# A change to a kernel

A Trainium2 kernel in Tile for eight cores. Each change is traced through the code before it is run; then its result is given, and at the end why.

## The inputs

From the reference program:

~~~python
kernel_name = 'mk_seq_preln_d1_jaxref_r8_46ca5b'
~~~

The reference program's inputs, by name, type and shape, before any split over the cores:

~~~text
L0_attn_x: bfloat16 [8, 512, 128]
L0_attn_Wk: bfloat16 [128, 128]
L0_attn_bk: bfloat16 [128]
L0_attn_Wv: bfloat16 [128, 512]
L0_attn_bv: bfloat16 [512]
L0_attn_Wf: bfloat16 [512, 128]
L0_attn_bf: bfloat16 [128]
L0_ffn_w_q: bfloat16 [128, 512]
L0_ffn_w_k: bfloat16 [128, 512]
L0_ffn_w_gate: bfloat16 [128, 64]
L0_ffn_value_experts: bfloat16 [8, 8, 128, 64]
L0_ffn_output_experts: bfloat16 [8, 8, 64, 128]
~~~

## The kernel

This version passes the check below.

~~~python
from concourse import mybir
F32 = mybir.dt.float32
BF = mybir.dt.bfloat16
HF = mybir.dt.float16
ALU = mybir.AluOpType
ACT = mybir.ActivationFunctionType
AX = mybir.AxisListType
def input_shard_spec():
    return {"L0_attn_x": (("core_a", "core_b", "hbm"), None, None)}
class Plan:
    HOP = 0.19
    def __init__(self, slots):
        self.busy = {e: [] for e in "ADG"}
        self.pe = 0.0
        self.work = {}
        self.slots = {k: [0.0] * n for k, n in slots.items()}
        self.ev = {}
        self.streams = []
    def when(self, *names):
        return max((self.ev.get(n, INF) for n in names), default=0.0)
    def peek(self, eng, cost, after):
        t = after
        for a, b in self.busy[eng]:
            if t + cost <= a:
                break
            t = max(t, b)
        return t
    def op(self, eng, cost, after):
        t = self.peek(eng, cost, after)
        self.busy[eng].append((t, t + cost))
        self.busy[eng].sort()
        return t + cost + self.HOP
    def chain(self, after, *ops):
        for eng, cost in ops:
            after = self.op(eng, cost, after)
        return after
    def rush(self, after, *ops):
        for eng, cost in ops:
            self.op(eng, cost, after)
            after += 0.25 + cost + self.HOP
        return after
    def best(self, after, lean=0.0, **cost):
        e = min(cost, key=lambda e: self.peek(e, cost[e], after) + cost[e] - (lean if e == "G" else 0.0))
        return e, self.op(e, cost[e], after)
    def take(self, tag):
        self.slots[tag].remove(min(self.slots[tag]))
    def give(self, tag, t):
        self.slots[tag].append(t)
    def add(self, prio, gen):
        self.streams.append([prio, gen, next(gen)])
    def start_of(self, req):
        t = max(req[0]() if callable(req[0]) else req[0], self.pe)
        need = {}
        for tag in req[2]:
            need[tag] = need.get(tag, 0) + 1
        for tag, n in need.items():
            have = sorted(self.slots[tag])
            t = max(t, have[n - 1] if len(have) >= n else INF)
        return t
    def run_pe(self, t, cost):
        while cost > 1e-9:
            w = int((t + 8.7) // 3.413)
            slow = 1.6 if w > 4 and self.work.get(w - 1, 0.0) < 1.57 else 1.0
            part = min(cost, ((w + 1) * 3.413 - 8.7 - t) / slow + 1e-6)
            self.work[w] = self.work.get(w, 0.0) + part
            t += part * slow
            cost -= part
        return t
    def run(self):
        while self.streams:
            at = [(self.start_of(x[2]), x[0]() if callable(x[0]) else x[0], i) for i, x in enumerate(self.streams)]
            first = min(at)[0]
            assert first < INF, "no stream can go on"
            t, _, i = min((a for a in at if a[0] <= first + 0.03), key=lambda a: a[1])
            x = self.streams[i]
            for tag in x[2][2]:
                self.take(tag)
            self.pe = self.run_pe(t, x[2][1])
            try:
                x[2] = x[1].send(self.pe + self.HOP)
            except StopIteration:
                del self.streams[i]
INF = float("inf")
PRIO = {
    "pre": [0, -1, 0.5, 0.5],
    "scores1": 1,
    "values1": 2,
    "post1": [0, 0, 0, 0],
    "qk2": [2.4, 2.4, 2.4, 2.4],
    "values2": [2.5, 2.5, 2.5, 2.5],
    "scores2": [2.45, 2.45, 2.45, 2.45],
    "attend2": [3, 3, 3, 3],
    "out2": [3.1, 3.1, 3.1, 3.1],
}
GELU = {1: [0, 1], 2: [2], 3: [3]}
RS_MIN, RS_MAX = 1e-30, 1e25
def kernel(tc, ins, outs):
    nc = tc.nc
    out = outs[0]
    x_d = ins["L0_attn_x"]
    NT = 4
    gdram = [nc.dram_tensor(f"gate_rows{t}", [64, 128], BF) for t in range(NT)]
    from contextlib import ExitStack
    with ExitStack() as es:
        cst = es.enter_context(tc.sbuf_pool(name="cst", bufs=1))
        per = es.enter_context(tc.sbuf_pool(name="per", bufs=1))
        gp = es.enter_context(tc.sbuf_pool(name="gp", bufs=4))
        g1p = es.enter_context(tc.sbuf_pool(name="g1p", bufs=1))
        wk = es.enter_context(tc.sbuf_pool(name="wk", bufs=2))
        pp = es.enter_context(tc.sbuf_pool(name="pp", bufs=6))
        p2p = es.enter_context(tc.sbuf_pool(name="p2p", bufs=10))
        yp = es.enter_context(tc.sbuf_pool(name="yp", bufs=3))
        ps_sc = es.enter_context(tc.psum_pool(name="ps_sc", bufs=2))
        ps_py = es.enter_context(tc.psum_pool(name="ps_py", bufs=3))
        ps_a1 = es.enter_context(tc.psum_pool(name="ps_a1", bufs=3))
        warm_in = cst.tile([128, 512], BF, name="warm_in")
        nc.gpsimd.memset(warm_in[:].bitcast(F32), 0.0)
        def warm(n):
            wt = ps_sc.tile([128, 512], F32, name="warm", tag="sc")
            for _ in range(n):
                nc.tensor.matmul(wt[:], warm_in[:, 0:128], warm_in[:], start=True, stop=True)
        xb = cst.tile([128, NT, 128], BF, name="xb")
        nc.sync.dma_start(out=xb[:, 0, :], in_=x_d[0, 0:128, :])
        nc.sync.dma_start(out=xb[:, 1:NT, :], in_=x_d[0, 128:512, :].rearrange("(t p) d -> p t d", p=128))
        Wk = cst.tile([128, 128], BF, name="Wk")
        nc.scalar.dma_start(out=Wk[:], in_=ins["L0_attn_Wk"][:, :])
        Wv = cst.tile([128, 512], BF, name="Wv")
        nc.sync.dma_start(out=Wv[:], in_=ins["L0_attn_Wv"][:, :])
        bias = cst.tile([128, 768], BF, name="bias")
        nc.gpsimd.memset(bias[:], 0.0)
        nc.scalar.dma_start(out=bias[0:1, 0:128], in_=ins["L0_attn_bk"][:].unsqueeze(0))
        nc.scalar.dma_start(out=bias[0:1, 128:640], in_=ins["L0_attn_bv"][:].unsqueeze(0))
        nc.scalar.dma_start(out=bias[0:1, 640:768], in_=ins["L0_attn_bf"][:].unsqueeze(0))
        e0 = cst.tile([128, 128], BF, name="e0")
        nc.vector.memset(e0[:], 0.0)
        nc.vector.memset(e0[0:1, :], 1.0)
        Wf = cst.tile([128, 4, 128], BF, name="Wf")
        Wf32 = cst.tile([128, 4, 128], F32, name="Wf32")
        Wg = cst.tile([128, 64], BF, name="Wg")
        nc.sync.dma_start(out=Wg[:], in_=ins["L0_ffn_w_gate"][:, :])
        nc.sync.dma_start(out=Wf[:], in_=ins["L0_attn_Wf"][:, :].rearrange("(c p) d -> p c d", p=128))
        Wq2 = cst.tile([128, 512], BF, name="Wq2")
        nc.sync.dma_start(out=Wq2[:], in_=ins["L0_ffn_w_q"][:, :])
        Wk2 = cst.tile([128, 512], BF, name="Wk2")
        nc.sync.dma_start(out=Wk2[:], in_=ins["L0_ffn_w_k"][:, :])
        VE = cst.tile([128, 8, 8, 64], BF, name="VE")
        for e in range(8):
            nc.sync.dma_start(out=VE[:, :, e, :], in_=ins["L0_ffn_value_experts"][e, :, :, :].rearrange("h d k -> d h k"))
        OE = cst.tile([128, 4, 8, 128], BF, name="OE")
        for h in range(8):
            nc.sync.dma_start(
                out=OE[64 * (h % 2) : 64 * (h % 2) + 64, h // 2, :, :],
                in_=ins["L0_ffn_output_experts"][:, h, :, :].rearrange("e k d -> k e d"),
            )
        ones_f = cst.tile([128, 128], F32, name="ones_f")
        nc.vector.memset(ones_f[:], 1.0)
        id_f = cst.tile([128, 128], F32, name="id_f")
        nc.gpsimd.affine_select(
            out=id_f[:], in_=ones_f[:], pattern=[[-1, 128]], compare_op=ALU.is_equal, fill=0.0, base=0, channel_multiplier=1
        )
        id_h = cst.tile([128, 128], HF, name="id_h")
        nc.vector.tensor_copy(id_h[:], id_f[:])
        id_b = cst.tile([128, 128], BF, name="id_b")
        nc.vector.tensor_copy(id_b[:], id_f[:])
        neg4 = cst.tile([128, 4, 128], BF, name="neg4")
        nc.vector.memset(neg4[:].rearrange("p a q -> p (a q)"), 0.0)
        nc.gpsimd.affine_select(
            out=neg4[:], in_=neg4[:], pattern=[[0, 4], [1, 128]], compare_op=ALU.is_ge, fill=-1e30, base=0, channel_multiplier=-1
        )
        mhalf = cst.tile([128, NT], F32, name="mhalf")
        nc.vector.memset(mhalf[:], -0.5)
        QM = [per.tile([128, 4, 4, 128], HF, name=f"QM{t}") for t in range(NT)]
        qM2 = [per.tile([128, 4, 2, 128], BF, name=f"qM2_{t}") for t in range(NT)]
        zero = cst.tile([128, 256], F32, name="zero")
        nc.vector.memset(zero[:], 0.0)
        nc.vector.memset(QM[0][:].rearrange("p s j q -> p (s j q)").bitcast(F32), 0.0)
        for t in (1, 3):
            nc.scalar.copy(
                QM[t][:].rearrange("p s j q -> p (s j q)").bitcast(F32).rearrange("p (a b) -> p a b", a=4),
                zero[:].unsqueeze(1).to_broadcast([128, 4, 256]),
            )
        KT = per.tile([128, NT, 4, 128], HF, name='KT')
        Qx = [per.tile([128, 16, 4, 8], HF, name=f"Qx{t}") for t in range(NT)]
        Kx = [per.tile([128, 16, 4, 8], HF, name=f"Kx{t}") for t in range(NT)]
        Vh = [per.tile([128, 16, 33], BF, name=f"Vh{t}") for t in range(NT)]
        Vl = [per.tile([128, 16, 32], BF, name=f"Vl{t}") for t in range(NT)]
        V2 = [per.tile([128, 8, 65], BF, name=f"V2_{t}") for t in range(NT)]
        def pads(t):
            nc.gpsimd.memset(Qx[t][:, :, 3, :], 0.0)
            nc.gpsimd.memset(Kx[t][:, :, 3, :], 0.0)
            nc.gpsimd.memset(Vh[t][:, :, 32:33], 1.0)
            nc.gpsimd.memset(V2[t][:, :, 64:65], 1.0)
        kT2 = [per.tile([128, 4, 128], BF, name=f"kT2_{t}") for t in range(NT)]
        x2T_ = [per.tile([128, 2, 128], HF, name=f"x2T{t}") for t in range(NT)]
        gm_ = [per.tile([128, 8, 8], BF, name=f"gm{t}") for t in range(NT)]
        gmB = [None] * NT
        xx1 = [per.tile([128, 128], F32, name=f"xx1_{t}") for t in range(NT)]
        xn = [per.tile([128, 128], F32, name=f"xn{t}") for t in range(NT)]
        own = [per.tile([128, 128], BF, name=f"own{t}") for t in range(NT)]
        every = [per.tile([128, 8, 128], BF, name=f"every{t}") for t in range(NT)]
        late = {}
        def rstd_of(var, n, tag):
            ve = wk.tile([128, n], F32, name=f"ve_{tag}", tag=f"ve_{tag}")
            nc.vector.tensor_scalar(ve[:], var, 1e-5, None, op0=ALU.add)
            r = wk.tile([128, n], F32, name=f"r_{tag}", tag=f"r_{tag}")
            late["r23"] = nc.gpsimd.tensor_tensor(r[:], ve[:], mhalf[:, 0:n], op=ALU.pow)
            return r
        o1 = per.tile([128, NT, 16, 32], F32, name="o1")
        o2 = [per.tile([128, 8, 64], BF, name=f"o2_{t}") for t in range(NT)]
        RS = per.tile([128, NT, 24], F32, name="RS")
        mv1 = per.tile([128, NT, 2], F32, name="mv1")
        SLOTS = {"sc": 2, "a1": 3, "py": 3, "p": 6, "p2": 10}
        pl = Plan(SLOTS)
        safe = False
        def copier(e):
            return {"A": nc.scalar.copy, "D": nc.vector.tensor_copy}[e]
        def mm(n):
            return max(n / 1.95, 25) / 1000 + 0.003
        def ln1(ts):
            for t in ts:
                st = wk.tile([128, 6], F32, name="st", tag="st")
                nc.vector.bn_stats(st[:], xb[:, t, :])
                nc.vector.bn_aggr(mv1[:, t, :], st[:])
            return rstd_of(mv1[:, ts[0] : ts[-1] + 1, 1], len(ts), f"ln1{ts[0]}")
        def prologue(t, r1, t0):
            yield t0, 0.0, []
            pads(t)
            x1 = wk.tile([128, 128], F32, name="x1", tag="x1")
            if t == 1:
                with tc.issue_after(late["kt", 0].ins):
                    nc.vector.tensor_scalar(x1[:], xb[:, t, :], mv1[:, t, 0:1], r1, op0=ALU.subtract, op1=ALU.mult)
            else:
                nc.vector.tensor_scalar(x1[:], xb[:, t, :], mv1[:, t, 0:1], r1, op0=ALU.subtract, op1=ALU.mult)
            qx = Qx[t][:]
            xs = wk.tile([128, 2, 128], HF, name="xs", tag="xs")
            nc.vector.tensor_copy(xs[:, 0, :], x1[:])
            nc.vector.tensor_tensor(xs[:, 1, :], x1[:], xs[:, 0, :], op=ALU.subtract)
            xhv = xs[:, 0, :].rearrange("p (h d) -> p h d", d=8)
            if t:
                pl.op("G", 0.38, t0 + 0.5)
            cp = nc.vector.tensor_copy if t == 0 else nc.gpsimd.tensor_copy
            cp(qx[:, :, 0:2, :], xhv.unsqueeze(2).to_broadcast([128, 16, 2, 8]))
            cp(qx[:, :, 2, :], xs[:, 1, :].rearrange("p (h d) -> p h d", d=8))
            nc.gpsimd.tensor_tensor(xx1[t][:], x1[:], xb[:, t, :], op=ALU.add)
            if t == 0:
                tc.no_sync_barrier()
            tx = pl.chain(t0, ("D", 0.6))
            tq = pl.chain(tx, ("D", 0.23) if t == 0 else ("G", 0.57))
            e = yield tx, 2 * mm(128), ["py"]
            pt = ps_py.tile([128, 2, 128], HF, name="pt", tag="py")
            nc.tensor.transpose(pt[:, 0, :], xs[:, 0, :], id_h[:])
            nc.tensor.transpose(pt[:, 1, :], xs[:, 1, :], id_h[:])
            x1T = wk.tile([128, 2, 128], HF, name="x1T", tag="x1T")
            who, tT = pl.best(e, A=0.264, D=0.2)
            copier(who)(x1T[:], pt[:])
            pl.give("py", tT)
            e = yield max(tq, 0), 4 * mm(128), ["py"]
            qs = qx.rearrange("p (s j) a d -> p s (j a d)", s=4)
            pq = ps_py.tile([128, 4, 128], HF, name="pq", tag="py")
            for s in range(4):
                nc.tensor.transpose(pq[:, s, :], qs[:, s, :], id_h[:])
            if t < 2:
                d = e
                for j in range(4):
                    who, tj = pl.best(e, A=0.478, D=0.331)
                    copier(who)(QM[t][32 * j : 32 * j + 32, :, j, :], pq[32 * j : 32 * j + 32, :, :])
                    d = max(d, tj)
                pl.give("py", d)
                pl.ev["QM", t] = d
            else:
                QT = wk.tile([128, 4, 128], HF, name="QT", tag="QT")
                who, d = pl.best(e, A=0.478, D=0.331)
                copier(who)(QT[:], pq[:])
                pl.give("py", d)
                for j in range(4):
                    nc.sync.dma_start(out=QM[t][32 * j : 32 * j + 32, :, j, :], in_=QT[32 * j : 32 * j + 32, :, :])
                pl.ev["QM", t] = d + 3.0
            e = yield tT, 3 * mm(128), ["py"]
            pk = ps_py.tile([128, 128], F32, name="pk", tag="py")
            nc.tensor.matmul(pk[:], x1T[:, 0, :], Wk[:], start=True, stop=False)
            nc.tensor.matmul(pk[:], x1T[:, 1, :], Wk[:], start=False, stop=False)
            nc.tensor.matmul(pk[:], e0[:], bias[:, 0:128], start=False, stop=True)
            kx = Kx[t][:]
            pkv = pk[:].rearrange("p (h d) -> p h d", d=8)
            nc.vector.tensor_copy(kx[:, :, 0:4:2, :], pkv.unsqueeze(2).to_broadcast([128, 16, 2, 8]))
            late["kx", t] = nc.vector.tensor_tensor(kx[:, :, 1, :], pkv, kx[:, :, 0, :], op=ALU.subtract)
            tk = pl.chain(e, ("D", 0.56))
            pl.give("py", tk)
            pl.ev["kx", t] = tk
            if t == 0:
                warm(5)
            e = yield tk, 4 * mm(128), ["py"]
            ks = kx.rearrange("p (s j) a d -> p s (j a d)", s=4)
            pk2 = ps_py.tile([128, 4, 128], HF, name="pk2", tag="py")
            for s in range(4):
                nc.tensor.transpose(pk2[:, s, :], ks[:, s, :], id_h[:])
            who, d = pl.best(e, A=0.478, D=0.331) if t else ("D", pl.op("D", 0.331, e))
            late["kt", t] = copier(who)(KT[:, t, :, :], pk2[:])
            pl.give("py", d)
            pl.ev["KT", t] = d
            e = yield tT, 3 * mm(512), ["py"]
            pv = ps_py.tile([128, 512], F32, name="pv", tag="py")
            nc.tensor.matmul(pv[:], x1T[:, 0, :], Wv[:], start=True, stop=False)
            nc.tensor.matmul(pv[:], x1T[:, 1, :], Wv[:], start=False, stop=False)
            nc.tensor.matmul(pv[:], e0[:], bias[:, 128:640], start=False, stop=True)
            pvv = pv[:].rearrange("p (h d) -> p h d", d=32)
            nc.scalar.copy(Vh[t][:, :, 0:32], pvv)
            nc.vector.tensor_tensor(Vl[t][:], pvv, Vh[t][:, :, 0:32], op=ALU.subtract)
            d = pl.chain(e, ("A", 0.478), ("D", 0.602))
            pl.give("py", d)
            pl.ev["V", t] = d
        units = []
        for t in range(NT):
            for u in range(2):
                for kb in [t] + list(range(t)):
                    for ss in range(2):
                        units.append((t, u, kb, ss))
        P = {}
        def scores1():
            for n, (t, u, kb, ss) in enumerate(units):
                e = yield (lambda t=t, kb=kb: pl.when(("QM", t), ("KT", kb))), mm(512) * (1 + (kb == t)), ["sc", "p"]
                s_ = 2 * u + ss
                sc = ps_sc.tile([128, 4, 128], F32, name="sc", tag="sc")
                nc.tensor.matmul(sc[:], KT[:, kb, s_, :], QM[t][:, s_, :, :], start=True, stop=kb != t)
                if kb == t:
                    nc.tensor.matmul(sc[:], id_b[:], neg4[:], start=False, stop=True)
                p = pp.tile([128, 4, 128], F32, name="p", tag="p")
                nc.scalar.activation(p[:], sc[:], ACT.Exp)
                x = pl.op("A", 0.478, e)
                pl.give("sc", x)
                hi = p[:].bitcast(BF).rearrange("p h (q two) -> p h q two", two=2)[:, :, :, 1]
                lo = pp.tile([128, 4, 128], BF, name="lo", tag="lo")
                who, d = pl.best(x, D=0.602, G=1.217, lean=0.5)
                (nc.gpsimd if who == "G" else nc.vector).tensor_tensor(lo[:], p[:], hi, op=ALU.subtract)
                P[n] = (hi, lo)
                pl.ev["lo", n] = d
        def values1():
            acc = None
            for n, (t, u, kb, ss) in enumerate(units):
                first = kb == t and ss == 0
                lastkb = kb == (t - 1 if t else 0)
                e = yield (lambda n=n, kb=kb: pl.when(("lo", n), ("V", kb))), 12 * 0.028, ["a1"] if first else []
                hi, lo = P.pop(n)
                if first:
                    acc = ps_a1.tile([128, 8, 33], F32, name="acc", tag="a1")
                for j in range(4):
                    h = 8 * u + 4 * ss + j
                    a = 4 * ss + j
                    nc.tensor.matmul(acc[:, a, :], hi[:, j, :], Vh[kb][:, h, :], start=first and j == 0, stop=False, skip_group_check=True)
                    nc.tensor.matmul(acc[:, a, 0:32], hi[:, j, :], Vl[kb][:, h, :], start=False, stop=False, skip_group_check=True)
                for j in range(4):
                    h = 8 * u + 4 * ss + j
                    a = 4 * ss + j
                    nc.tensor.matmul(acc[:, a, :], lo[:, j, :], Vh[kb][:, h, :], start=False, stop=lastkb, skip_group_check=True)
                pl.give("p", e)
                if lastkb and ss == 1:
                    rs = RS[:, t, 8 * u : 8 * u + 8]
                    nc.vector.reciprocal(rs, acc[:, :, 32])
                    nc.vector.tensor_tensor(
                        o1[:, t, 8 * u : 8 * u + 8, :], acc[:, :, 0:32], rs.unsqueeze(2).to_broadcast([128, 8, 32]), op=ALU.mult
                    )
                    d = pl.chain(e, ("D", 0.45))
                    pl.give("a1", d)
                    if u == 1:
                        pl.ev["o1", t] = d
                        if t in last_of:
                            start_post(last_of[t])
        last_of = GELU
        def start_post(ts):
            n = len(ts)
            g = g1p.tile([128, n, 4, 128], F32, name="g", tag=f"g{n}")
            nc.scalar.activation(
                g[:].rearrange("p t c n -> p (t c n)"), o1[:, ts[0] : ts[-1] + 1, :, :].rearrange("p t h d -> p (t h d)"), ACT.Gelu
            )
            d = pl.op("A", 1.283 + 0.5 * n + 1.283, pl.when(*[("o1", t) for t in ts])) - 1.283
            for i, t in enumerate(ts):
                pl.add(PRIO["post1"][t], post1(t, g[:, i, :, :], d))
        wf_ready = []
        def post1(t, g, t0):
            if not wf_ready:
                wf_ready.append(late["r23"])
                with tc.issue_after(wf_ready[0].ins):
                    nc.gpsimd.tensor_copy(Wf32[:], Wf[:])
            if not safe:
                with tc.issue_after(wf_ready[0].ins):
                    nc.gpsimd.memset(qM2[t][:].rearrange("p c j q -> p (c j q)").bitcast(F32), 0.0)
            e = yield t0, 4 * 0.135, ["py"]
            with tc.high_priority():
                pg = ps_py.tile([128, 4, 128], F32, name="pg", tag="py")
                for c in range(4):
                    nc.tensor.transpose(pg[:, c, :], g[:, c, :], id_f[:])
                gT = wk.tile([128, 4, 128], F32, name="gT", tag="gT")
                who, d = pl.best(e, A=0.478, D=0.598)
                copier(who)(gT[:], pg[:])
                pl.give("py", d)
            e = yield d, 1.0, ["py"]
            with tc.high_priority():
                pw = ps_py.tile([128, 128], F32, name="pw", tag="py")
                nc.tensor.matmul(pw[:], e0[:], bias[:, 640:768], start=True, stop=False)
                for c in range(4):
                    nc.tensor.matmul(pw[:], gT[:, c, :], Wf32[:, c, :], start=False, stop=c == 3)
                nc.vector.tensor_tensor(xn[t][:], pw[:], xx1[t][:], op=ALU.add)
                st = wk.tile([128, 6], F32, name="st2", tag="st")
                nc.vector.bn_stats(st[:], xn[t][:])
                mv = wk.tile([128, 2], F32, name="mv2", tag="mv2")
                nc.vector.bn_aggr(mv[:], st[:])
                r = rstd_of(mv[:, 1:2], 1, "ln2")
                x2 = wk.tile([128, 128], F32, name="x2", tag="x2")
                nc.vector.tensor_scalar(x2[:], xn[t][:], mv[:, 0:1], r[:], op0=ALU.subtract, op1=ALU.mult)
                x2s = wk.tile([128, 2, 128], HF, name="x2s", tag="x2s")
                nc.vector.tensor_copy(x2s[:, 0, :], x2[:])
                nc.vector.tensor_tensor(x2s[:, 1, :], x2[:], x2s[:, 0, :], op=ALU.subtract)
                pl.give("py", pl.op("D", 0.2, e))
                d = pl.rush(e, ("D", 0.75), ("G", 0.5), ("D", 0.7))
            e = yield d, 2 * mm(128), ["py"]
            with tc.high_priority():
                pt = ps_py.tile([128, 2, 128], HF, name="pt2", tag="py")
                nc.tensor.transpose(pt[:, 0, :], x2s[:, 0, :], id_h[:])
                nc.tensor.transpose(pt[:, 1, :], x2s[:, 1, :], id_h[:])
                x2T = x2T_[t]
                who, d = pl.best(e, A=0.264, D=0.2)
                copier(who)(x2T[:], pt[:])
                pl.give("py", d)
                pl.ev["x2T", t] = d
            e = yield d, 2 * mm(64), ["py"]
            with tc.high_priority():
                lg = ps_py.tile([128, 8, 8], F32, name="lg", tag="py")
                lgf = lg[:].rearrange("p h e -> p (h e)")
                nc.tensor.matmul(lgf, x2T[:, 0, :], Wg[:], start=True, stop=False)
                nc.tensor.matmul(lgf, x2T[:, 1, :], Wg[:], start=False, stop=True)
                lmax = wk.tile([128, 8], F32, name="lmax", tag="lmax")
                nc.vector.tensor_reduce(lmax[:], lg[:], axis=AX.X, op=ALU.max)
                th = wk.tile([128, 8], F32, name="th", tag="th")
                nc.scalar.activation(th[:], lmax[:], ACT.Tanh, scale=0.5)
                oh = wk.tile([128, 8, 8], F32, name="oh", tag="oh")
                nc.vector.tensor_tensor(oh[:], lg[:], lmax[:].unsqueeze(2).to_broadcast([128, 8, 8]), op=ALU.is_equal)
                gt = wk.tile([128, 8], F32, name="gt", tag="gt")
                nc.vector.tensor_scalar(gt[:], th[:], 0.5, 0.5, op0=ALU.mult, op1=ALU.add)
                gm = gm_[t]
                nc.vector.tensor_tensor(gm[:], oh[:], gt[:].unsqueeze(2).to_broadcast([128, 8, 8]), op=ALU.mult)
                d = pl.rush(e, ("D", 0.13))
                pl.give("py", d + 0.2)
                d = pl.rush(d, ("A", 0.1), ("D", 0.3))
                pl.ev["gm", t] = d
            e = yield d, mm(128), ["py"]
            with tc.high_priority():
                pgm = ps_py.tile([64, 128], BF, name="pgm", tag="py")
                nc.tensor.transpose(pgm[:], gm[:].rearrange("p h e -> p (h e)"), id_b[:])
                gmT = wk.tile([64, 128], BF, name="gmT", tag="gmT")
                nc.vector.tensor_copy(gmT[:], pgm[:])
                d = pl.op("D", 0.13, e)
                pl.give("py", d)
                nc.sync.dma_start(out=gdram[t][:, :], in_=gmT[:])
                gmB[t] = gp.tile([128, 4, 8, 128], BF, name=f"gmB{t}", tag="gmB")
                for h2 in range(2):
                    src = gdram[t][:, :].rearrange("(hp two e) n -> two hp (e n)", two=2, e=8)[h2, :, :]
                    nc.sync.dma_start(
                        out=gmB[t][64 * h2 : 64 * h2 + 64, :, :, :].rearrange("p hp e n -> p hp (e n)"), in_=src.partition_broadcast(64)
                    )
                pl.ev["gmB", t] = d + 8.5
        def prio(name):
            return lambda: PRIO[name][now.get(name, 0)]
        now = {}
        def qk2():
            for t in range(NT):
                now["qk2"] = t
                x2T = x2T_[t]
                for W in (Wq2, Wk2):
                    e = yield (lambda t=t: pl.when(("x2T", t))), 4 * mm(128), ["py"]
                    pq = ps_py.tile([128, 4, 128], F32, name="pq2", tag="py")
                    for c in range(4):
                        nc.tensor.matmul(pq[:, c, :], W[:, 128 * c : 128 * c + 128], x2T[:, 0, :], start=True, stop=True)
                    if W is Wk2:
                        who, d = pl.best(e, A=0.478, D=0.598)
                        copier(who)(kT2[t][:], pq[:])
                        pl.ev["k2", t] = d
                    else:
                        d = e
                        for j in range(2):
                            who, dj = pl.best(e, A=0.478, D=0.598)
                            copier(who)(qM2[t][64 * j : 64 * j + 64, :, j, :], pq[64 * j : 64 * j + 64, :, :])
                            d = max(d, dj)
                        pl.ev["q2", t] = d
                    pl.give("py", d)
        def values2():
            for t in range(NT):
                now["values2"] = t
                x2T = x2T_[t]
                def gmv(h, t=t):
                    return gm_[t][:, h, :].unsqueeze(1).to_broadcast([128, 64, 8])
                va = None
                G = [None, None]
                tG = [0.0, 0.0]
                vend = 0.0
                for step in ("Y0", "Y1", "Y2", "Y3", "Y4", "Y5", "V0", "Y6", "Y7", "V1"):
                    h = int(step[1])
                    if step[0] == "Y":
                        e = yield (lambda t=t: pl.when(("gm", t))), mm(512), ["py"]
                        if h % 4 == 0:
                            G[h // 4] = wk.tile([128, 4, 64, 8], BF, name="G", tag="G")
                        py = ps_py.tile([128, 64, 8], F32, name="py", tag="py")
                        nc.tensor.matmul(py[:], x2T[:, 0, :], VE[:, h, :, :].rearrange("p e k -> p k e"), start=True, stop=True)
                        Gh = G[h // 4][:, h % 4, :, :]
                        direct = pl.peek("D", 0.602, e) + 0.602
                        ta = pl.peek("A", 0.478, e) + 0.478 + pl.HOP
                        via = min(pl.peek("D", 0.335, ta) + 0.335, pl.peek("G", 1.05, ta) + 1.05)
                        if direct <= via - 0.5:
                            nc.vector.tensor_tensor(Gh, py[:], gmv(h), op=ALU.mult)
                            d = pl.op("D", 0.602, e)
                            pl.give("py", d)
                        else:
                            Y = yp.tile([128, 64, 8], BF, name="Y", tag="Y")
                            nc.scalar.copy(Y[:], py[:])
                            d = pl.op("A", 0.478, e)
                            pl.give("py", d)
                            who, d = pl.best(d, D=0.335, G=1.05, lean=0.4)
                            (nc.gpsimd if who == "G" else nc.vector).tensor_tensor(Gh, Y[:], gmv(h), op=ALU.mult)
                        tG[h // 4] = max(tG[h // 4], d)
                    else:
                        e = yield tG[h], 8 * mm(256), ["a1"] if h == 0 else []
                        if h == 0:
                            va = ps_a1.tile([128, 8, 64], F32, name="va", tag="a1")
                        for x in range(8):
                            nc.tensor.matmul(
                                va[:, 4 * h : 4 * h + 4, :], id_b[:], G[h][:, :, :, x], start=h == 0 and x == 0, stop=x == 7, skip_group_check=True
                            )
                        if h == 1:
                            who, d = pl.best(e, A=0.478, D=0.598)
                            copier(who)(V2[t][:, :, 0:64], va[:])
                            pl.give("a1", d)
                            pl.ev["V2", t] = d
        units2 = [(t, u, kb) for t in range(NT) for u in range(2) for kb in range(t + 1)]
        P2 = {}
        def scores2():
            for n, (t, u, kb) in enumerate(units2):
                now["scores2"] = t
                e = yield (lambda t=t, kb=kb: pl.when(("q2", t), ("k2", kb))), 2 * mm(256), ["sc", "p2"]
                sc = ps_sc.tile([128, 4, 128], F32, name="sc2", tag="sc")
                for c_ in range(2):
                    c = 2 * u + c_
                    nc.tensor.matmul(sc[:, 2 * c_ : 2 * c_ + 2, :], kT2[kb][:, c, :], qM2[t][:, c, :, :], start=c_ == 0, stop=True, skip_group_check=True)
                p = p2p.tile([128, 4, 128], BF, name="p2", tag="p2")
                nc.scalar.activation(p[:], sc[:], ACT.Exp, scale=0.125)
                d = pl.op("A", 0.478, e)
                pl.give("sc", d)
                if kb == t:
                    nc.gpsimd.affine_select(
                        out=p[:], in_=p[:], pattern=[[0, 4], [1, 128]], compare_op=ALU.is_ge, fill=0.0, base=0, channel_multiplier=-1
                    )
                    d = pl.op("G", 0.58, d)
                P2[n] = p
                pl.ev["p2", n] = d
        def attend2():
            acc = None
            for n, (t, u, kb) in enumerate(units2):
                now["attend2"] = t
                e = yield (lambda n=n, kb=kb, t=t: pl.when(("p2", n), ("V2", kb), ("V2", t) if kb == 0 else ("p2", n))), 4 * 0.036, ["a1"] if kb == 0 else []
                p = P2.pop(n)
                if kb == 0:
                    acc = ps_a1.tile([128, 4, 65], F32, name="acc2", tag="a1")
                for c in range(4):
                    nc.tensor.matmul(
                        acc[:, c, :], p[:, c, :], V2[kb][:, 4 * u + c, :], start=kb == 0 and c == 0, stop=kb == t, skip_group_check=True
                    )
                pl.give("p2", e)
                if kb == t:
                    rs = RS[:, t, 16 + 4 * u : 20 + 4 * u]
                    nc.vector.reciprocal(rs, acc[:, :, 64])
                    nc.vector.tensor_tensor(
                        o2[t][:, 4 * u : 4 * u + 4, :], acc[:, :, 0:64], rs.unsqueeze(2).to_broadcast([128, 4, 64]), op=ALU.mult
                    )
                    d = pl.chain(e, ("D", 0.43))
                    pl.give("a1", d)
                    pl.ev["o2", t, u] = d
        def out2():
            for t in range(NT):
                now["out2"] = t
                e = yield (lambda t=t: pl.when(("o2", t, 0), ("o2", t, 1), ("gmB", t))), 4 * mm(128), ["py", "a1"]
                po = ps_py.tile([128, 4, 128], BF, name="po", tag="py")
                for hp in range(4):
                    nc.tensor.transpose(po[:, hp, :], o2[t][:, 2 * hp : 2 * hp + 2, :].rearrange("p a k -> p (a k)"), id_b[:])
                if t == NT - 1 and not safe:
                    warm(1)
                pf = ps_a1.tile([128, 128], F32, name="pf", tag="a1")
                for hp in range(4):
                    og = yp.tile([128, 8, 128], BF, name="og", tag="og")
                    nc.vector.tensor_tensor(og[:], po[:, hp, :].unsqueeze(1).to_broadcast([128, 8, 128]), gmB[t][:, hp, :, :], op=ALU.mult)
                    d = pl.op("D", 0.602, e)
                    if hp == 3:
                        pl.give("py", d)
                    e2 = yield d, 8 * mm(128), []
                    for x in range(8):
                        nc.tensor.matmul(pf[:], og[:, x, :], OE[:, hp, x, :], start=hp == 0 and x == 0, stop=hp == 3 and x == 7)
                nc.vector.tensor_tensor(own[t][:], pf[:], xn[t][:], op=ALU.add)
                pl.give("a1", pl.op("D", 0.2, e2))
                if not safe and t < NT - 1:
                    send(t)
        def send(t):
            with tc.collective(replica_groups=[list(range(8))], shared_outs=[every[t][:]], sems=1) as cc:
                (recv,) = cc.sems
                cc.remote_dma_broadcast_einops(every[t][:], own[t][:], remote_sem=recv, repeat="R p f -> S p R f")
                cc.wait_inc(recv, 16, acquire=[every[t][:]])
            nc.sync.dma_start(out=out[:, 128 * t : 128 * t + 128, :].rearrange("r p d -> p r d"), in_=every[t][:])
        ones_b = cst.tile([128, 128], BF, name="ones_b")
        nc.gpsimd.memset(ones_b[:], 1.0)
        nc.gpsimd.memset(QM[2][:].rearrange("p s j q -> p (s j q)").bitcast(F32), 0.0)
        flag = per.tile([128, 2], BF, name="flag")
        flags = per.tile([128, 8, 2], BF, name="flags")
        bad_i = per.tile([1, 1], mybir.dt.int32, name="bad_i")
        def guard():
            e = yield (lambda: pl.when(("o2", NT - 1, 0), ("o2", NT - 1, 1))), 0.0, []
            allr = RS[:].rearrange("p t c -> p (t c)")
            c1 = wk.tile([128, 24 * NT], F32, name="c1", tag="c1")
            nc.vector.tensor_scalar(c1[:], allr, RS_MIN, None, op0=ALU.is_ge)
            c2 = wk.tile([128, 24 * NT], F32, name="c2", tag="c2")
            nc.vector.scalar_tensor_tensor(c2[:], allr, RS_MAX, c1[:], op0=ALU.is_le, op1=ALU.mult)
            okp = wk.tile([128, 1], BF, name="okp", tag="okp")
            nc.vector.tensor_reduce(okp[:], c2[:], axis=AX.X, op=ALU.min)
            e = yield pl.chain(e, ("D", 0.4)), 0.05, ["py"]
            cnt = ps_py.tile([128, 1], F32, name="cnt", tag="py")
            nc.tensor.matmul(cnt[:], ones_b[:], okp[:], start=True, stop=True)
            nc.vector.tensor_scalar(flag[:], cnt[:].to_broadcast([128, 2]), 127.5, None, op0=ALU.is_lt)
            pl.give("py", pl.op("D", 0.1, e))
            with tc.collective(replica_groups=[list(range(8))], shared_outs=[flags[:]], sems=1) as cc:
                (recv,) = cc.sems
                cc.remote_dma_broadcast_einops(flags[:], flag[:], remote_sem=recv, repeat="R p f -> S p R f")
                cc.wait_inc(recv, 16, acquire=[flags[:]])
            m4 = wk.tile([1, 4, 2], F32, name="m4", tag="m4")
            nc.gpsimd.tensor_tensor(m4[:], flags[0:1, 0:4, :], flags[0:1, 4:8, :], op=ALU.add)
            nc.gpsimd.tensor_tensor(m4[:, 0:2, :], m4[:, 0:2, :], m4[:, 2:4, :], op=ALU.add)
            nc.gpsimd.tensor_tensor(m4[:, 0, :], m4[:, 0, :], m4[:, 1, :], op=ALU.add)
            nc.gpsimd.tensor_copy(bad_i[:], m4[:, 0, 0:1])
        def row_softmax(srow, w, scale, prob, rs):
            m = wk.tile([128, 1], F32, name="m", tag="m")
            nc.vector.tensor_reduce(m[:], srow, axis=AX.X, op=ALU.max)
            nc.vector.tensor_scalar(m[:], m[:], -scale, None, op0=ALU.mult)
            l = wk.tile([128, 1], F32, name="l", tag="l")
            nc.scalar.activation(prob, srow, ACT.Exp, scale=scale, bias=m[:], accum_out=l[:])
            nc.vector.reciprocal(rs[:], l[:])
        def safe1():
            for t in range(NT):
                w = 128 * (t + 1)
                for h in range(16):
                    s_, j = h // 4, h % 4
                    yield 0.0, 1.0, []
                    sc = ps_sc.tile([128, 512], F32, name="sc", tag="sc")
                    nc.tensor.matmul(
                        sc[:, 0:w].rearrange("p (t k) -> p t k", k=128), QM[t][:, s_, j, :], KT[:, 0 : t + 1, s_, :], start=True, stop=False
                    )
                    nc.tensor.matmul(sc[:, w - 128 : w], neg4[:, 0, :], id_b[:], start=False, stop=True)
                    p = pp.tile([128, 512], F32, name="p", tag="p")
                    rs = wk.tile([128, 1], F32, name="rs", tag="rs")
                    row_softmax(sc[:, 0:w], w, 1.0, p[:, 0:w], rs)
                    pt = ps_py.tile([128, NT, 128], F32, name="ptf", tag="py")
                    for kb in range(t + 1):
                        nc.tensor.transpose(pt[:, kb, :], p[:, 128 * kb : 128 * kb + 128], id_f[:])
                    pT = pp.tile([128, NT, 128], F32, name="pTf", tag="p")
                    nc.vector.tensor_copy(pT[:, 0 : t + 1, :], pt[:, 0 : t + 1, :])
                    hi = pT[:].bitcast(BF).rearrange("p h (q two) -> p h q two", two=2)[:, :, :, 1]
                    lo = pp.tile([128, NT, 128], BF, name="lo", tag="lo")
                    nc.vector.tensor_tensor(lo[:, 0 : t + 1, :], pT[:, 0 : t + 1, :], hi[:, 0 : t + 1, :], op=ALU.subtract)
                    acc = ps_a1.tile([128, 32], F32, name="acc", tag="a1")
                    for kb in range(t + 1):
                        nc.tensor.matmul(acc[:], hi[:, kb, :], Vh[kb][:, h, 0:32], start=kb == 0, stop=False)
                        nc.tensor.matmul(acc[:], hi[:, kb, :], Vl[kb][:, h, :], start=False, stop=False)
                        nc.tensor.matmul(acc[:], lo[:, kb, :], Vh[kb][:, h, 0:32], start=False, stop=kb == t)
                    nc.vector.tensor_scalar(o1[:, t, h, :], acc[:], rs[:], None, op0=ALU.mult)
                pl.ev["o1", t] = 0.0
                if t in last_of:
                    start_post(last_of[t])
        def safe2():
            for t in range(NT):
                w = 128 * (t + 1)
                for h in range(8):
                    c, j = h // 2, h % 2
                    yield (lambda t=t: pl.when(("q2", t), ("k2", t), ("V2", t))), 1.0, []
                    sc = ps_sc.tile([128, 512], F32, name="sc2", tag="sc")
                    for kb in range(t + 1):
                        nc.tensor.matmul(sc[:, 128 * kb : 128 * kb + 128], qM2[t][:, c, j, :], kT2[kb][:, c, :], start=kb == 0, stop=False)
                    nc.tensor.matmul(sc[:, w - 128 : w], neg4[:, 0, :], id_b[:], start=False, stop=True)
                    p = p2p.tile([128, 512], BF, name="p2", tag="p2")
                    rs = wk.tile([128, 1], F32, name="rs", tag="rs")
                    row_softmax(sc[:, 0:w], w, 0.125, p[:, 0:w], rs)
                    pt = ps_py.tile([128, NT, 128], BF, name="ptb", tag="py")
                    for kb in range(t + 1):
                        nc.tensor.transpose(pt[:, kb, :], p[:, 128 * kb : 128 * kb + 128], id_b[:])
                    pT = p2p.tile([128, NT, 128], BF, name="pTb", tag="p2")
                    nc.vector.tensor_copy(pT[:, 0 : t + 1, :], pt[:, 0 : t + 1, :])
                    acc = ps_a1.tile([128, 64], F32, name="acc2", tag="a1")
                    for kb in range(t + 1):
                        nc.tensor.matmul(acc[:], pT[:, kb, :], V2[kb][:, h, 0:64], start=kb == 0, stop=kb == t)
                    nc.vector.tensor_scalar(o2[t][:, h, :], acc[:], rs[:], None, op0=ALU.mult)
                    if h % 4 == 3:
                        pl.ev["o2", t, h // 4] = 0.0
        def pre(t, t0):
            yield (lambda: max(t0, pl.when(("kx", 0)) - 0.2)), 0.0, []
            yield (lambda: pl.when(("KT", 0)) - 0.4), 0.0, []
            if t not in late:
                if t == 1:
                    r = ln1([1])
                else:
                    with tc.issue_after(late["kt", 0].ins):
                        r = ln1([2, 3])
                    d = pl.chain(t0, ("D", 0.62), ("G", 0.66))
                    pl.op("G", 0.55 + 4 * 0.45, d)
                    pl.op("A", 1.9, t0 - 2.0)
                for i in [1] if t == 1 else [2, 3]:
                    late[i] = r[:, i - 2 : i - 1] if i > 1 else r
            yield from prologue(t, late[t], t0 + 1.0)
        with tc.manual_schedule(engines={mybir.EngineType.PE}):
            warm(10)
            ra = ln1([0])
            pl.add(-2, prologue(0, ra[:, 0:1], 3.2))
            for t in (1, 2, 3):
                pl.add(PRIO["pre"][t], pre(t, 5.6 + t))
            pl.add(PRIO["scores1"], scores1())
            pl.add(PRIO["values1"], values1())
            for i, stream in enumerate((qk2, values2, scores2, attend2, out2)):
                pl.add(prio(stream.__name__), stream())
            pl.add(-1, guard())
            pl.run()
        safe = True
        tc.no_sync_barrier()
        bad = nc.values_load(bad_i[0:1, 0:1], min_val=0, max_val=8)
        with tc.If(bad != 0, preferred_fallthrough_block=False):
            pl = Plan(SLOTS)
            pl.ev.update({("QM", t): 0.0 for t in range(NT)})
            with tc.manual_schedule(engines={mybir.EngineType.PE}):
                pl.add(1, safe1())
                pl.add(2, safe2())
                pl.add(3, out2())
                pl.add(2.4, qk2())
                pl.add(2.5, values2())
                pl.run()
            for t in range(NT - 1):
                send(t)
        send(NT - 1)
~~~

## The check

Each version is built for the chip and then run in the instruction-level simulator with its race detector on. The run must end, and the outputs must be finite and agree with the reference within bounds. A version can fail by a data race, a semaphore race, a deadlock, NaN or inf, wrong values, a read of memory that it has not written, or a refusal by the build. The simulator fills memory that was never written with NaN and refuses most reads of bytes that still belong to an earlier tile. Tile gives a tile its slot at its first write; tiles of one tag take their slots in the order in which the code first writes them, while other ready work may be reordered; a deadlock over slots is found when the kernel is built. The race detector takes semaphore waits and drains, with what follows from them, as order. Queue order serves between TensorE's matmuls and transposes, except in the row-tile case below; on another engine it does not order a compute instruction's write after an earlier compute instruction's read, whatever the distance. It also counts as data races, when nothing orders them, two engines on one PSUM bank and 32-partition quadrant, reads included; two matmuls from different row tiles of one tiling mode into one bank and quadrant; and two Pool instructions in which different Q7 cores both read or both write the same 16 partitions, the cores being counted from each operand's start partition. A wait on an engine's compute instruction covers its earlier compute instructions. Most reads of SBUF or PSUM bytes last written under another tensor's name are refused, padding included.

## Change 1, to the kernel above

~~~diff
--- before.py
+++ after.py
@@ -82,17 +82,18 @@
                 del self.streams[i]
 INF = float("inf")
 PRIO = {
-    "pre": [0, -1, 0.5, 0.5],
-    "scores1": 1,
-    "values1": 2,
-    "post1": [0, 0, 0, 0],
-    "qk2": [2.4, 2.4, 2.4, 2.4],
-    "values2": [2.5, 2.5, 2.5, 2.5],
-    "scores2": [2.45, 2.45, 2.45, 2.45],
-    "attend2": [3, 3, 3, 3],
-    "out2": [3.1, 3.1, 3.1, 3.1],
+    "pre": [0.1, -0.06, 0.37, 0.86],
+    "scores1": -0.83,
+    "values1": 2.94,
+    "post1": [1.33, 1.62, 0.95, -0.94],
+    "qk2": [-0.74, 3.41, 3.4, -0.95],
+    "values2": [2.02, 1.47, -0.63, 1.13],
+    "scores2": [1.53, 3.64, 3.22, 2.4],
+    "attend2": [1.54, 0.31, 3.5, 1.74],
+    "out2": [3.86, 3.86, 2.53, 2.13],
 }
-GELU = {1: [0, 1], 2: [2], 3: [3]}
+START = [0.0, 5, 5, 10.09]
+GELU = {0: [0], 1: [1], 2: [2], 3: [3]}
 RS_MIN, RS_MAX = 1e-30, 1e25
 def kernel(tc, ins, outs):
     nc = tc.nc
@@ -104,10 +105,10 @@
     with ExitStack() as es:
         cst = es.enter_context(tc.sbuf_pool(name="cst", bufs=1))
         per = es.enter_context(tc.sbuf_pool(name="per", bufs=1))
-        gp = es.enter_context(tc.sbuf_pool(name="gp", bufs=4))
+        gp = es.enter_context(tc.sbuf_pool(name="gp", bufs=3))
         g1p = es.enter_context(tc.sbuf_pool(name="g1p", bufs=1))
         wk = es.enter_context(tc.sbuf_pool(name="wk", bufs=2))
-        pp = es.enter_context(tc.sbuf_pool(name="pp", bufs=6))
+        pp = es.enter_context(tc.sbuf_pool(name="pp", bufs=8))
         p2p = es.enter_context(tc.sbuf_pool(name="p2p", bufs=10))
         yp = es.enter_context(tc.sbuf_pool(name="yp", bufs=3))
         ps_sc = es.enter_context(tc.psum_pool(name="ps_sc", bufs=2))
@@ -209,7 +210,7 @@
         o2 = [per.tile([128, 8, 64], BF, name=f"o2_{t}") for t in range(NT)]
         RS = per.tile([128, NT, 24], F32, name="RS")
         mv1 = per.tile([128, NT, 2], F32, name="mv1")
-        SLOTS = {"sc": 2, "a1": 3, "py": 3, "p": 6, "p2": 10}
+        SLOTS = {"sc": 2, "a1": 3, "py": 3, "p": 8, "p2": 10}
         pl = Plan(SLOTS)
         safe = False
         def copier(e):
@@ -575,7 +576,7 @@
         def out2():
             for t in range(NT):
                 now["out2"] = t
-                e = yield (lambda t=t: pl.when(("o2", t, 0), ("o2", t, 1), ("gmB", t))), 4 * mm(128), ["py", "a1"]
+                e = yield (lambda t=t: max(pl.when(("o2", t, 0), ("o2", t, 1), ("gmB", t)), pl.ev["out", t - 3] + 8.5 if t >= 3 else 0.0)), 4 * mm(128), ["py", "a1"]
                 po = ps_py.tile([128, 4, 128], BF, name="po", tag="py")
                 for hp in range(4):
                     nc.tensor.transpose(po[:, hp, :], o2[t][:, 2 * hp : 2 * hp + 2, :].rearrange("p a k -> p (a k)"), id_b[:])
@@ -593,6 +594,7 @@
                         nc.tensor.matmul(pf[:], og[:, x, :], OE[:, hp, x, :], start=hp == 0 and x == 0, stop=hp == 3 and x == 7)
                 nc.vector.tensor_tensor(own[t][:], pf[:], xn[t][:], op=ALU.add)
                 pl.give("a1", pl.op("D", 0.2, e2))
+                pl.ev["out", t] = e2
                 if not safe and t < NT - 1:
                     send(t)
         def send(t):
@@ -712,7 +714,7 @@
             ra = ln1([0])
             pl.add(-2, prologue(0, ra[:, 0:1], 3.2))
             for t in (1, 2, 3):
-                pl.add(PRIO["pre"][t], pre(t, 5.6 + t))
+                pl.add(PRIO["pre"][t], pre(t, START[t]))
             pl.add(PRIO["scores1"], scores1())
             pl.add(PRIO["values1"], values1())
             for i, stream in enumerate((qk2, values2, scores2, attend2, out2)):
~~~

### Trace

**Step 1. The diff, hunk by hunk.**
- `PRIO`: new numbers for every stream, among them `"post1": [1.33, 1.62, 0.95, -0.94]`. They set the order in which `Plan.run` emits TensorE work.
- `START`: new start times for `pre(1..3)`, used only in the plan.
- `GELU = {0: [0], 1: [1], 2: [2], 3: [3]}`: one Gelu tile per t, so every `g` has n = 1 and tag `g1` in `g1p` (bufs=1).
- `gp` bufs 4 to 3 (tag `gmB`), and `pp` bufs 6 to 8 (tags `p`, `lo`), with `SLOTS["p"]` 8.
- `out2`: the start for t = 3 also takes `pl.ev["out", 0] + 8.5`, and `pl.ev["out", t] = e2` is added.
- `pre(t, START[t])` replaces `5.6 + t`.

**Step 2. Space.** `gmB` is 4·8·128·2 = 8192 bytes per partition, so one buffer fewer saves 8192. The old tag `g2` (4096 bytes) vanishes. `p` is 2048 and `lo` 1024, so two more of each add 6144. The sum falls by 6144 bytes, and PSUM pools are unchanged. Space closes.

**Step 3. The new name `("out", t-3)`.** Is it set before it is read? The lambda for t = 3 is created after the t = 2 trip, and `pl.ev["out", t] = e2` ran at the end of trip 0. The indexing is guarded by `if t >= 3`. In the safe block `pl` is rebound, but a fresh `out2()` fills the new plan's `ev` likewise. No KeyError arises.

**Step 4. `p` slots.** Plan and pool both say 8. `scores1` takes one per unit, and `values1` gives it back after the last `lo` matmul. `p` and `lo` are freed in unit order, so the two agree.

**Step 5. `gmB` with three slots, main part.** The fourth `gmB` written needs the first one's release, which comes from `out2`'s `og` multiplications. If the order is 0, 1, 2, 3, `gmB[3]` waits on `out2(0)`, which is emitted before `out2(3)`, and nothing in `out2(0)` needs `gmB[3]`. Could `gmB[0]` be written fourth? `post1(0)` begins after o1 of block 0, while `post1(3)` needs all forty units of `values1`, whose priority 2.94 loses to 1.33 whenever both can start. The main part closes on that.

**Step 6. `g` with one slot, main part.** Now g0, g1, g2, g3 share one slot. The write of g(t+1) waits until `nc.tensor.transpose(pg[:, c, :], g[:, c, :], id_f[:])` of post1(t) is done. TensorE is under `tc.manual_schedule(engines={mybir.EngineType.PE})`, so its order is the written one. The question is whether post1(3), at -0.94, can be emitted before post1(2). The block of t = 3 has 2·4·2 = 16 `values1` units at 0.336, about 5.4 µs. post1(2) becomes startable about 2 µs after o1(2), and a freed `py` goes to it before the lower-priority takers. Overtaking looks improbable. The same holds for post1(2) over post1(1), with 12 units. The exact plan cannot be replayed in full by hand.

**Step 7. The safe block is built too, with another plan.** `tc.If(bad != 0, ...)` is decided at run time, so its body is traced and scheduled in every build. There `pl.add(1, safe1())` gives safe1 priority 1, and `start_post` adds post1 streams with `PRIO["post1"][t]`. Before the change these were all 0, below 1, so each post1 went ahead of safe1 once ready. Now t = 0 has 1.33 and t = 1 has 1.62, both above 1.

Trips by hand: safe1 yields `0.0, 1.0, []`, so it can always start at `self.pe`.
- Send 16 ends t = 0, at pe of about 16. `pl.ev["o1", 0] = 0.0`, then `start_post([0])`. The Gelu in the plan runs on empty "A": 1.283 + 0.5 + 1.283 = 3.066, and d = 3.066 + 0.19 - 1.283 = 1.97. post1(0) can start at pe, as all three `py` are free in the plan.
- The candidates are safe1 (start pe, priority 1) and post1(0) (start pe, priority 1.33). `min(..., key=lambda a: a[1])` takes safe1. The other streams have start INF, since `x2T`, `gm`, `q2`, `o2` are missing.
- This repeats for sends 17 to 32. `start_post([1])` adds post1(1) at d of about 5.04, already past, priority 1.62. safe1 wins again.
- Send 48 ends t = 2. `start_post([2])` adds post1(2), d about 8.1, priority 0.95. Now 0.95 < 1 < 1.33 < 1.62, so post1(2) is picked next.

The written TensorE order therefore puts the transposes of g2 before those of g0 and g1.

**Step 8. What that order does to the one `g1` slot.** The Gelu activations are written in `start_post` order: g0, g1, g2, and their first writes keep it. With bufs=1, g1 is written only after the release of g0, which depends on post1(0)'s four transposes. g2 waits for the release of g1, thus for post1(1)'s transposes. post1(2)'s transposes wait for g2. On TensorE, post1(2)'s transposes stand ahead of post1(0)'s and post1(1)'s. The chain is closed: post1(2) transposes, g2 write, g1 release, post1(1) transposes, g1 write, g0 release, post1(0) transposes, each of which lies behind the first on the TensorE stream.

Does any other line break the circle? `tc.high_priority()` wraps the transposes but cannot move TensorE work in a manual schedule. All four tiles carry `tag=f"g{n}"` with n = 1, and `g1p` has bufs=1. The passing version had g01 under `g2` and only t = 2, 3 under `g1`, with post1 at priority 0: post1(2) then came before post1(3). The circle stays.

**Step 9. `gmB` in the safe block.** Order of writing there begins with t = 2, and post1(3), at -0.94, also precedes post1(0) and post1(1). The order 2, 3, 0, 1 makes `gmB[1]` wait for the release of `gmB[2]`, read in `out2(2)`, which is emitted after `out2(1)`, the reader of `gmB[1]`. That is a second circle of the same kind.

**Step 10. Weighing.** Space, the new event and the `p` slots hold, and the main schedule is probably sound. The safe block's order rests on integer-like comparisons (0.95 < 1 < 1.33), not on close timings, and it is scheduled whether or not the flag is set. The forecast is a slot deadlock over tag `g1`, found when the kernel is built, with `gmB` as a second one behind it.

Verdict before the run: it deadlocks (chance of passing: 5 in 100).

### Result

The version deadlocked.

~~~text
concourse.bass_interp.DeadlockException: Deadlock detected!
Tile g_2967 (needed by I-2968, InstActivation from kernel.py::373) is waiting for a slot of tag 'g1' of pool 'g1p' (bufs=1); all of that tag's slots are held by g_2549.
If the tiles on a line above must be live at the same time, raise bufs= for their tag or give some of them another tag.
Core 0, ins I-3450, InstActivation from kernel.py::373 deadlocked waiting for instruction I-2968, InstActivation from kernel.py::373 to start in instruction I-3450
Core 0, ins I-3452, InstMatmult from kernel.py::392 deadlocked waiting for instruction I-3450, InstActivation from kernel.py::373 to complete in instruction I-3452
Core 0, ins I-3453, InstMatmult from kernel.py::392 deadlocked waiting for instruction I-3450, InstActivation from kernel.py::373 to complete in instruction I-3453
Core 0, ins I-3453, InstMatmult from kernel.py::392 deadlocked waiting for instruction I-3452, InstMatmult from kernel.py::392 to start in instruction I-3453
Core 0, ins I-3454, InstMatmult from kernel.py::392 deadlocked waiting for instruction I-3453, InstMatmult from kernel.py::392 to start in instruction I-3454
Core 0, ins I-3455, InstMatmult from kernel.py::392 deadlocked waiting for instruction I-3454, Ins
~~~

## Trying a fix

Steps 7 and 8 found it. Tile g_2967 (g1), needed by I-2968, waits for the `g1` slot held by g_2549 (g0). I-3450 writes g2, and I-3452 to I-3454 are post1(2)'s transposes; the message is cut there. A repair must put each post1 before `safe1`, which also mends step 9's `gmB` circle.

~~~diff
--- before.py
+++ after.py
@@ -376,5 +376,5 @@
             d = pl.op("A", 1.283 + 0.5 * n + 1.283, pl.when(*[("o1", t) for t in ts])) - 1.283
             for i, t in enumerate(ts):
-                pl.add(PRIO["post1"][t], post1(t, g[:, i, :, :], d))
+                pl.add(0 if safe else PRIO["post1"][t], post1(t, g[:, i, :, :], d))
         wf_ready = []
         def post1(t, g, t0):
~~~

In the safe block every post1 now has priority 0 against 1 for `safe1`, and its six requests end well within the next sixteen sends. So g0 to g3 and `gmB[0]` to `gmB[3]` are written and released in order, and three `gmB` slots suffice because `out2(0)` precedes `out2(3)`. Space and the main plan stay as they were. The message names no slot fault there; a race or second deadlock hidden by the first is the remaining risk, a small one. Chance of passing: 89 in 100.

The patched version passed the check.

The passing run confirms the priority cure, and with `g1` still at one slot it bears out the main order too; the patched version was not run on a chip. It gives up the new `post1` priorities in the safe block only. "A repair must put each post1 before `safe1`" is too strict: `tag=f"g{ts[0]}"` would also open the `g1` circle, since each tile would then have a slot of its own. "six requests" is false: `post1` yields five. No sends of `safe1` follow `post1(3)`. "which also mends step 9's `gmB` circle" is false: there was no such circle.

## Why change 1 failed

The rule, from the message and the check: a tile waits while all its tag's slots are held, and first writes of one tag keep the written order, so where a tag has one slot, under a manual TensorE order the TensorE reads that free it must be written in that order too. Before the change, tiles 0 and 1 shared one `g2` tile, `g1` served only 2 and 3, and equal priorities below 1 kept their order.

On a chip. The build stops while the instructions are being ordered, so no program exists and nothing reaches a chip.

The trace in hindsight. Step 7 decided it, with the pick of `post1(2)` at 0.95 over `safe1`; step 8 closed the circle.

Step 9 is false: "makes `gmB[1]` wait for the release of `gmB[2]`". Three slots would hold 2, 3 and 0. Tile allocates from a free pool, so any release serves, and `out2(0)`, which frees `gmB[0]`, is written before `out2(1)`. Step 10 repeats the error: "with `gmB` as a second one behind it". Step 5 rests on the same slip, "needs the first one's release"; it does no harm there, since `out2(0)` is the first to free a slot in the order 0, 1, 2, 3. The patched version writes the tiles in that order in the safe block, so its pass does not test the order 2, 3, 0, 1.

Step 6 left the main plan unreplayed, as a guess. The patched version keeps the one-slot `g1` tag and the main priorities, and its build finds no deadlock there, which bears the guess out.

To carry over. When priorities or tile grouping change under a manual TensorE order, replay the emission order in every traced block, fallback arms included, and compare it with the order of first writes for each tag; with more than one slot, ask whether any holder is released earlier, not just the oldest.
